# Constant rows of K for the score matmul: filled by DMA from a small tile instead of GpSimd memsets, with the Pool, SP and PE waits and the order of the DVE statistics adjusted

A Trainium2 kernel in raw Bass, reviewed for correctness before it was run.

## The reference

~~~python
import numpy as np
import jax
import jax.numpy as jnp
def _softmax(x, axis=-1):
    return jax.nn.softmax(x, axis=axis)
def _gelu(x):
    return jax.nn.gelu(x, approximate=True)
def _silu(x):
    return jax.nn.silu(x)
def _sigmoid(x):
    return jax.nn.sigmoid(x)
def _layernorm(x, axis=-1, eps=1e-05):
    m = jnp.mean(x, axis=axis, keepdims=True)
    v = jnp.var(x, axis=axis, keepdims=True)
    return (x - m) / jnp.sqrt(v + eps)
def _scatter_add(tgt, idx, src, axis=0):
    return tgt.at[idx].add(src)
def _segment_sum(src, seg, n):
    return jax.ops.segment_sum(src, seg, n)
kernel_name = 'mk_seq_preln_d1_jaxref_r4_7a21b0'
def setup_inputs(seed: int=0):
    np.random.seed(seed)
    _w = jnp.asarray
    def _L0_attn_setup():
        import jax, jax.numpy as jnp
        import numpy as np
        N_EMBD = 256
        N_HEAD = 16
        HEAD = N_EMBD // N_HEAD
        key = jax.random.key(seed)
        ks = jax.random.split(key, 6)
        B, S = (4, 512)
        scale = 1.0 / np.sqrt(N_EMBD)
        return {'x': jax.random.normal(ks[0], (B, S, N_EMBD), dtype=jnp.float32), 'Wq': jax.random.normal(ks[1], (N_EMBD, N_EMBD), dtype=jnp.float32) * scale, 'Wk': jax.random.normal(ks[2], (N_EMBD, N_EMBD), dtype=jnp.float32) * scale, 'Wv': jax.random.normal(ks[3], (N_EMBD, N_EMBD), dtype=jnp.float32) * scale, 'Wo': jax.random.normal(ks[4], (N_EMBD, N_EMBD), dtype=jnp.float32) * scale, 'bo': jnp.zeros((N_EMBD,), dtype=jnp.float32)}
    _L0_attn_in = _L0_attn_setup()
    def _L0_ffn_setup():
        import jax, jax.numpy as jnp
        import numpy as np
        INT8_MAX = 127.0
        def _absmax_scale(x, axes):
            amax = jnp.max(jnp.abs(x), axis=axes, keepdims=True)
            return jnp.maximum(amax, 1e-12) / INT8_MAX
        key = jax.random.key(seed)
        k1, k2 = jax.random.split(key)
        lhs = jax.random.normal(k1, (4, 2048, 256), dtype=jnp.float32)
        rhs = jax.random.normal(k2, (256, 256), dtype=jnp.float32)
        return {'lhs': lhs, 'rhs': rhs}
    _L0_ffn_in = _L0_ffn_setup()
    _d = {'L0_attn_x': _L0_attn_in['x'], 'L0_attn_Wq': _L0_attn_in['Wq'], 'L0_attn_Wk': _L0_attn_in['Wk'], 'L0_attn_Wv': _L0_attn_in['Wv'], 'L0_attn_Wo': _L0_attn_in['Wo'], 'L0_attn_bo': _L0_attn_in['bo'], 'L0_ffn_rhs': _L0_ffn_in['rhs']}
    _x0 = _d['L0_attn_x']
    _d['L0_attn_x'] = jax.random.normal(jax.random.fold_in(jax.random.key(seed), 1), (4, 2048, 256), dtype=_x0.dtype)
    del _x0
    return _d
def reference(L0_attn_x, L0_attn_Wq, L0_attn_Wk, L0_attn_Wv, L0_attn_Wo, L0_attn_bo, L0_ffn_rhs):
    def _L0_attn_ref(x, Wq, Wk, Wv, Wo, bo):
        import jax, jax.numpy as jnp
        import numpy as np
        N_EMBD = 256
        N_HEAD = 16
        HEAD = N_EMBD // N_HEAD
        B, S, _ = x.shape
        def split_heads(t):
            return t.reshape(B, S, N_HEAD, HEAD).transpose(0, 2, 1, 3)
        q = split_heads(x @ Wq)
        k = split_heads(x @ Wk)
        v = split_heads(x @ Wv)
        scores = jnp.einsum('bhqd,bhkd->bhqk', q, k) * HEAD ** (-0.5)
        causal = jnp.tril(jnp.ones((S, S), dtype=bool))
        scores = jnp.where(causal, scores, -jnp.inf)
        weights = jax.nn.softmax(scores, axis=-1)
        out = jnp.einsum('bhqk,bhkd->bhqd', weights, v)
        out = out.transpose(0, 2, 1, 3).reshape(B, S, N_EMBD)
        return out @ Wo + bo
    def _L0_ffn_ref(lhs, rhs):
        import jax, jax.numpy as jnp
        import numpy as np
        INT8_MAX = 127.0
        def _absmax_scale(x, axes):
            amax = jnp.max(jnp.abs(x), axis=axes, keepdims=True)
            return jnp.maximum(amax, 1e-12) / INT8_MAX
        lhs_scale = _absmax_scale(lhs, (2,))
        rhs_scale = _absmax_scale(rhs, (0,))
        q_lhs = jnp.clip(jnp.round(lhs / lhs_scale), -INT8_MAX, INT8_MAX).astype(jnp.int8)
        q_rhs = jnp.clip(jnp.round(rhs / rhs_scale), -INT8_MAX, INT8_MAX).astype(jnp.int8)
        acc = jax.lax.dot_general(q_lhs, q_rhs, (((2,), (0,)), ((), ())), preferred_element_type=jnp.int32)
        return acc.astype(jnp.float32) * lhs_scale * rhs_scale
    x = L0_attn_x
    x = x + _L0_attn_ref(_layernorm(x, axis=-1), L0_attn_Wq, L0_attn_Wk, L0_attn_Wv, L0_attn_Wo, L0_attn_bo)
    x = x + _L0_ffn_ref(_layernorm(x, axis=-1), L0_ffn_rhs)
    return x
_drawn_inputs = setup_inputs
def setup_inputs(seed=0):
    import zlib
    import numpy as np
    out = dict(_drawn_inputs(seed))
    spreads = {'L0_attn_bo': (0.0, 0.1)}
    factors = {}
    for name, (base, spread) in spreads.items():
        noise = np.random.default_rng([zlib.crc32(name.encode()), seed]).standard_normal(out[name].shape)
        drawn = base * np.exp(spread * noise) if base else spread * noise
        out[name] = jnp.asarray(drawn.astype(out[name].dtype))
    for name, factor in factors.items():
        out[name] = (out[name] * factor).astype(out[name].dtype)
    return out
~~~

## The kernel before

This version passed the check below.

Parts that the change does not touch are left out, as marked.

~~~python
import concourse.bass as bass
from concourse import mybir
from contextlib import ExitStack
F32 = mybir.dt.float32
F16 = mybir.dt.float16
BF16 = mybir.dt.bfloat16
I32 = mybir.dt.int32
ALU = mybir.AluOpType
ACT = mybir.ActivationFunctionType
AX = mybir.AxisListType
B, S, D = 4, 2048, 256
H, DH = 16, 16
P = 128
CH = 512
NCH = S // CH
NC = B * NCH
TPC = CH // P
KC = D // P
G = 4
NG = H // G
ITS = B * NG
NT = S // P
VW = 288
VS = DH + 1
HROWS = 3 * DH
MPARTS = 2
SROWS = HROWS + MPARTS
HALF = 64
PARTS = 3
NEG = -3.0e38
EPS = 1e-5
MAGIC = 12582912.0
SCALE = float(DH) ** -0.5
WBOUND = 16.0
ONE = 32768.0
EXPONENT = 0x7F800000
TERMS = ((0, 0), (1, 0), (0, 1))
def steps_of_iteration():
    steps = []
    for c in reversed(range(NCH)):
        first = TPC * c
        steps += [(c, [(kb, 0, CH)]) for kb in range(first + 1)]
        steps += [(c, [(first + 1, 0, CH - P), (first + 3, CH - P, P)]), (c, [(first + 2, 0, CH // 2)])]
    return steps
STEPS = steps_of_iteration()
NSTEP = len(STEPS)
WIDE = [sum(n for _, _, n in parts) for _, parts in STEPS]
ON_DIAGONAL = [0, 1, 3, 2]
LAG = 3
PRING = 4
def value_blocks(k):
    _, parts = STEPS[k]
    if parts[0][2] == CH:
        return [(parts[0][0], at, at, CH // 2) for at in (0, CH // 2)]
    return [(kb, at, CH - n, n) for kb, at, n in parts]
def kinds_of_iteration():
    out = []
# ... lines 58 to 64 left out
KINDS = kinds_of_iteration()
DIAG = [([(0, 3, 0)], [384]), ([(1, 3, 0)], [384]), ([(0, 1, 0), (1, 1, 256)], [128, 384]),
# ... lines 67 to 69 left out
def order_of_turns():
    turns, tail = [], []
    for it in range(ITS):
        turns += [(it, kind) for kind in (KINDS if it else sorted(KINDS, key=lambda kind: max(chunks_of(kind))))]
        tail.append(len(turns))
        turns.append((it, None))
    return turns, tail
TURNS, TAIL = order_of_turns()
BEGUN = TAIL[0] + 1 + 12
RING = 3
ENDS = [k for k in range(NSTEP) if k + 1 == NSTEP or STEPS[k + 1][0] != STEPS[k][0]]
VALUES = [value_blocks(k) for k in range(NSTEP)]
BEFORE = (
# ... lines 83 to 92 left out
AHEAD = 9
def issued_before(field):
    total, out = 0, []
    for row in BEFORE:
        total += row[field]
        out.append(total)
    return out
BLOCKS = [(k, block) for k in range(NSTEP) for block in range(len(VALUES[k]))]
BEHIND_SCORES = sum(len(VALUES[k]) for k in range(NSTEP - LAG, NSTEP))
assert sum(row[0] + row[2] for row in BEFORE) == TAIL[1] - TAIL[0] and sum(row[1] for row in BEFORE) == len(BLOCKS)
def turns_until(it, pair):
    front, back = issued_before(0), issued_before(2)
# ... lines 105 to 109 left out
def build(nc, x, Wq, Wk, Wv, Wo, bo, Wf, out):
    x_t = x.rearrange("b s d -> (b s) d")
    out_t = out.rearrange("b s d -> (b s) d")
    def dram(name, shape, dt):
        return nc.dram_tensor(name, shape, dt, kind="Internal").ap()
    qk_d = [dram(n, (B * H, 2, DH, S), F16) for n in ("q_parts", "k_parts")]
    u_d = dram("unnormalised", (ITS * G, 32, S), F32)
    r_d = dram("inverse_sums", (ITS * G, S), F32)
    o_d = dram("normalised", (WHOLE * G, DH, S), F32)
    with ExitStack() as ctx:
        PS = ctx.enter_context(nc.psum_tensor("psum", [P, 8, 512], F32))
        identf = ctx.enter_context(nc.sbuf_tensor("identf", [P, P], F32))
        identb = ctx.enter_context(nc.sbuf_tensor("identb", [P, P], BF16))
        identh = ctx.enter_context(nc.sbuf_tensor("identh", [P, P], F16))
        maskid = ctx.enter_context(nc.sbuf_tensor("maskid", [P, 2, P], BF16))
        mask = ctx.enter_context(nc.sbuf_tensor("mask", [P, 2, P], BF16))
        eps = ctx.enter_context(nc.sbuf_tensor("eps", [P, 1], F32))
        scale = ctx.enter_context(nc.sbuf_tensor("score_scale", [P, 1], F32))
        F = last_phase_buffers(nc, ctx)
        F.vback = ctx.enter_context(nc.sbuf_tensor("f_vback", [P, KC], F32))
        with ExitStack() as inner:
            A = attention_buffers(nc, inner)
            M = max_pass_buffers(nc, inner)
            project(nc, x_t, Wq, Wk, Wv, qk_d, PS, identf, identb, identh, maskid, mask, eps, scale, A, M, F)
            attend(nc, x_t, qk_d, u_d, r_d, o_d, out_t, PS, identf, identb, identh, maskid, mask, eps, scale, Wo, bo, Wf, A, M, F)
class Attention:
    pass
def attention_buffers(nc, ctx):
    A = Attention()
    A.Q = [ctx.enter_context(nc.sbuf_tensor(f"Q{p}", [P, 2, S], F16)) for p in range(2)]
    A.K = [ctx.enter_context(nc.sbuf_tensor(f"K{p}", [P, 2, S], F16)) for p in range(2)]
    A.V = ctx.enter_context(nc.sbuf_tensor("V", [P, B * NT, VW], F32))
    A.chunk_in = [[ctx.enter_context(nc.semaphore(f"chunk_in{p}{c}")) for c in range(NCH)] for p in range(2)]
    A.stored = [ctx.enter_context(nc.semaphore(f"stored{s}")) for s in range(2)]
    A.STORES = 16 * 2 * 2 * KC
    A.LOADS = 8
    return A
def load_attention(sp, A, qk_d, it, c):
    p = it % 2
    cols = slice(c * CH, (c + 1) * CH)
    for st, i, both, once in ((A.Q[p], 0, 0, 2 * DH), (A.K[p], 1, DH, 0)):
        heads = qk_d[i][it * G:(it + 1) * G]
        for half in range(2):
            of = heads[half::2, :, :, cols]
            at = half * HALF
            sp.dma_start(st[at + both:at + both + 2 * DH, :, cols],
                         of.rearrange("h p d t -> (p d) h t")).then_inc(A.chunk_in[p][c], 16)
            sp.dma_start(st[at + once:at + once + DH, :, cols],
                         of[:, 0].rearrange("h d t -> d h t")).then_inc(A.chunk_in[p][c], 16)
def max_rows(sp, Q, M, it):
    sp.wait_ge(M.mT_ready, it + 1)
    for i in range(MPARTS):
        for half in range(2):
            row = half * HALF + HROWS + i
            at = i * G * NT + half * 2 * NT
            sp.dma_start(Q[it % 2][row:row + 1, :, :].rearrange("p h (q n) -> p (h q) n", n=P),
                         M.mT[at:at + 2 * NT, :]).then_inc(M.mrows_in, 16)
class MaxPass:
    pass
def max_pass_buffers(nc, ctx):
    M = MaxPass()
    M.pmax = ctx.enter_context(nc.sbuf_tensor("pmax", [P, 2, 2, NT, 4], F32))
    M.pblk = ctx.enter_context(nc.sbuf_tensor("pblk", [P, 2, 2, NCH, 4], F32))
    M.negm = ctx.enter_context(nc.sbuf_tensor("negm", [P, G * NT], F32))
    M.mparts = ctx.enter_context(nc.sbuf_tensor("mparts", [P, MPARTS, G * NT], F16))
    M.mT = ctx.enter_context(nc.sbuf_tensor("mT", [P, P], F16))
    M.mx_ready = ctx.enter_context(nc.semaphore("mx_ready"))
    M.mx_free = ctx.enter_context(nc.semaphore("mx_free"))
    M.comb = ctx.enter_context(nc.semaphore("comb"))
    M.mp_ready = ctx.enter_context(nc.semaphore("mp_ready"))
    M.mT_ready = ctx.enter_context(nc.semaphore("mT_ready"))
    M.mrows_in = ctx.enter_context(nc.semaphore("mrows_in"))
# ... lines 182 to 186 left out
def max_turn_on_pe(nc, pe, n, PS, A, M, identh, maskid, mask):
    Q, K, mx_ready, mx_free, MB = A.Q, A.K, M.mx_ready, M.mx_free, M.MB
    def max_bank(it, kind, half, bank):
        p, at = it % 2, half * HALF
        rows = slice(at, at + HROWS)
        if kind[0] == "off":
            _, pair, qt, kc = kind
            return nc.tensor.matmul(bank, Q[p][rows, pair, qt * P:(qt + 1) * P],
                                    K[p][rows, pair, kc * CH:(kc + 1) * CH], start=True, stop=True)
        _, a, u = kind
        segments, blocks = DIAG[u]
        for i in range(2):
            lo, mk = i * HALF, mask[at:at + HALF, i, i * HALF:P]
            if len(blocks) == 1:
                to = bank[:, blocks[0] + lo:blocks[0] + P]
            else:
# ... lines 203 to 205 left out
                to = to[:, :, blocks[0] - first + lo:blocks[0] - first + P]
                mk = mk.unsqueeze(1).to_broadcast([HALF, 2, P - lo])
            nc.tensor.matmul(to, maskid[at:at + HALF, i, :], mk, start=i == 0, stop=False,
                             skip_group_check=True)
        for j, (pair, t, col) in enumerate(segments):
            n = (t + 1) * P
            qt = a * TPC + t
            m = nc.tensor.matmul(bank[:, col:col + n], Q[p][rows, pair, qt * P:(qt + 1) * P],
                                 K[p][rows, pair, a * CH:a * CH + n], start=False,
                                 stop=j == len(segments) - 1, skip_group_check=True)
        return m
# ... lines 217 to 220 left out
    if kind is None:
        pe.wait_ge(M.mp_ready, it + 1)
        nc.tensor.transpose(PS[:, at, :].bitcast(F16)[:, 0:P],
                            M.mparts[:].rearrange("p x q -> p (x q)"), identh[:]).then_inc(mx_ready, 1)
        return
# ... lines 226 to 231 left out
def combine_maxima(nc, dve, it, M):
# ... lines 233 to 241 left out
    dve.wait_ge(comb, it * COMB + 2)
    nc.vector.tensor_scalar(mparts[:, 0, :], negm[:], 1.0 / ONE, None, ALU.mult).then_inc(comb, 1)
    dve.wait_ge(comb, it * COMB + 3)
    nc.vector.scalar_tensor_tensor(out=mparts[:, 1, :], in0=negm[:], scalar=1.0 / ONE, in1=mparts[:, 0, :],
                                   op0=ALU.mult, op1=ALU.subtract).then_inc(M.mp_ready, 1)
def take_maxima(nc, dve, it, PS, M):
# ... lines 248 to 250 left out
    dve.wait_ge(M.mx_ready, n + 1)
    nc.vector.tensor_copy(M.mT[:], PS[:, M.MB + 2 * (n % 2), :].bitcast(F16)[:, 0:P]).then_inc(M.mx_free, 1)
    dve.wait_ge(M.mx_free, n + 1)
    dve.sem_inc(M.mT_ready, 1)
# ... lines 255 to 278 left out
def last_phase_buffers(nc, ctx):
    def sb(name, shape, dt=F32):
        return ctx.enter_context(nc.sbuf_tensor("f_" + name, shape, dt))
    F = LastPhase()
# ... lines 283 to 287 left out
    F.xs = [sb(f"x{s}", [P, TPC, D]) for s in range(4)]
    F.us = [sb(f"us{s}", [P, KC, CH]) for s in range(4)]
    F.rs = [sb(f"rs{s}", [P, KC, CH]) for s in range(4)]
    F.x_in = [ctx.enter_context(nc.semaphore(f"f_x_in{s}")) for s in range(4)]
    F.group_u, F.group_r = (F.rs[s][:].rearrange("p k n -> p (k n)") for s in range(2))
    F.group_in, F.group_ready, F.group_out = (ctx.enter_context(nc.semaphore(n)) for n in
# ... lines 294 to 298 left out
ORDER = list(range(NC - NCH)) + list(reversed(range(NC - NCH, NC)))
WHOLE = ITS - NG
READY = NC - NCH
UNITS, DELAY, UNDER = 6, 3, 14
PERIODS = NC + DELAY + 2
ADDED = 0
INSIDE, BEHIND = (0, 1, 2, 3, 4, 5), (1, 5, 0, 2, 3, 4)
# ... lines 306 to 308 left out
def load_heads(sp, F, u_d, r_d, j, o, first, heads):
    s, b, c = j % 4, ORDER[j] // NCH, ORDER[j] % NCH
    rows = slice(first * DH, (first + heads) * DH)
    src = slice(b * H + o * (P // DH) + first, b * H + o * (P // DH) + first + heads)
    sp.dma_start(F.us[s][rows, o, :], u_d[src, 0:DH, c * CH:(c + 1) * CH]).then_inc(F.x_in[s], 16)
    inverses = r_d[src, c * CH:(c + 1) * CH].unsqueeze(1).to_broadcast([heads, DH, CH])
    sp.dma_start(F.rs[s][rows, o, :], inverses).then_inc(F.x_in[s], 16)
def load_last_phase(sp, F, x_t, u_d, r_d, o_d, j):
    s, b, c = j % 4, ORDER[j] // NCH, ORDER[j] % NCH
    for o in range(KC):
        if j < READY:
            src = slice(b * H + o * (P // DH), b * H + (o + 1) * (P // DH))
            sp.dma_start(F.us[s][:, o, :], o_d[src, :, c * CH:(c + 1) * CH]).then_inc(F.x_in[s], 16)
        else:
            load_heads(sp, F, u_d, r_d, j, o, 0, P // DH - (G if o + 1 == KC else 0))
    sp.dma_start(F.xs[s][:], x_t[ORDER[j] * CH:(ORDER[j] + 1) * CH, :]
                 .rearrange("(t p) d -> p t d", p=P)).then_inc(F.x_in[s], 16)
def loaded(j):
# ... lines 327 to 330 left out
def load_group(sp, F, u_d, r_d, gi):
    for half in range(2):
        rows, cols = slice(half * HALF, (half + 1) * HALF), slice(half * S // 2, (half + 1) * S // 2)
        heads = slice(gi * G, (gi + 1) * G)
        sp.dma_start(F.group_u[rows, :], u_d[heads, 0:DH, cols]).then_inc(F.group_in, 16)
        inverses = r_d[heads, cols].unsqueeze(1).to_broadcast([G, DH, S // 2])
        sp.dma_start(F.group_r[rows, :], inverses).then_inc(F.group_in, 16)
def store_group(sp, F, o_d, gi):
    sp.wait_ge(F.group_ready, gi + 1)
    for half in range(2):
        rows, cols = slice(half * HALF, (half + 1) * HALF), slice(half * S // 2, (half + 1) * S // 2)
        sp.dma_start(o_d[gi * G:(gi + 1) * G, :, cols], F.group_u[rows, :]).then_inc(F.group_out, 16)
def constants(nc, pool, identf, identb, identh, maskid, mask, eps, c_set, c_done):
    nc.gpsimd.memset(eps[:], EPS).then_inc(c_done, 1)
    for m in (identf, identh, identb, maskid, mask):
        nc.gpsimd.memset(m[:], 0.0).then_inc(c_set, 1)
    for k, m in enumerate((identf, identh, identb)):
        pool.wait_ge(c_set, k + 1)
        nc.gpsimd.affine_select(out=m[:], in_=m[:], compare_op=ALU.not_equal, fill=1.0, base=0,
                                pattern=[[-1, P]], channel_multiplier=1).then_inc(c_done, 1)
    pool.wait_ge(c_set, 5)
    for half in range(2):
        rows = slice(half * HALF, (half + 1) * HALF)
        pool.wait_ge(c_done, 4 + 4 * half)
        for i in range(2):
            nc.gpsimd.affine_select(out=maskid[rows, i, :], in_=maskid[rows, i, :],
                                    compare_op=ALU.not_equal, fill=1.0, base=i * HALF,
                                    pattern=[[-1, P]], channel_multiplier=1).then_inc(c_done, 1)
            nc.gpsimd.affine_select(out=mask[rows, i, :], in_=mask[rows, i, :], compare_op=ALU.is_ge,
                                    fill=NEG, base=i * HALF, pattern=[[-1, P]],
                                    channel_multiplier=1).then_inc(c_done, 1)
    pool.wait_ge(c_done, 12)
def project(nc, x_t, Wq, Wk, Wv, qk_d, PS, identf, identb, identh, maskid, mask, eps, scale, A, M, F):
    ctx = ExitStack()
    with ctx:
        def sb(name, shape, dt=F32):
            return ctx.enter_context(nc.sbuf_tensor(name, shape, dt))
        def sem(name):
            return ctx.enter_context(nc.semaphore(name))
        xs, xn = F.xs[0:2], F.xs[2:4]
        xp = [F.us[s][:].rearrange("p k n -> p (k n)").bitcast(F16).rearrange("p (i t d) -> p i t d", i=2, t=TPC)
              for s in range(2)]
        xT = [F.rs[s][:].rearrange("p k n -> p (k n)").bitcast(F16).rearrange("p (i k n) -> p i k n", i=2, k=KC)
              for s in range(2)]
        w = [sb(f"w{n}", [P, KC, D]) for n in "qkv"]
        wp = [sb(f"wp{n}", [P, 2, KC, D], F16) for n in "qkv"]
        vT = sb("vT", [P, 2, KC, D], F16)
        cmax, cinv = sb("v_cmax", [P, KC]), sb("v_cinv", [P, KC])
        nmean = [sb(f"nmean{s}", [P, TPC]) for s in range(2)]
        stats = [sb(f"stats{s}", [P, TPC, 6]) for s in range(2)]
        mv = [sb(f"mv{s}", [P, TPC, 2]) for s in range(2)]
        std = [sb(f"std{s}", [P, TPC]) for s in range(2)]
        rstd = [sb(f"rstd{s}", [P, TPC]) for s in range(2)]
        part = [[sb(f"part{s}{i}", [P, 2 * KC, CH], F16) for i in range(2)] for s in range(2)]
        wmax = sb("wmax_qk", [P, 2])
        gmax = sb("gmax", [2, 1])
        gpow = sb("gpow", [2, 1])
        gdiag = sb("gdiag", [2, 2])
        ones2 = sb("ones2", [2, P])
        wpow = sb("wpow", [P, 2])
        winv = sb("winv_qk", [P, 2])
        c_set, c_done = sem("c_set"), sem("c_done")
        w_in = sem("w_in")
        wv_in = sem("wv_in")
        x_in = [sem(f"x_in{s}") for s in range(2)]
        fixed = sem("fixed")
        pmax_set = sem("pmax_set")
        wmax_ready = sem("wmax_ready")
        wmaxT = sem("wmaxT")
        pow_ready = sem("pow_ready")
        pow_spread = sem("pow_spread")
        w_step = sem("w_step")
        w_scaled = sem("w_scaled")
        vT_raw = sem("vT_raw")
# ... lines 405 to 408 left out
        xh_ready = sem("xh_ready")
        xl_ready = sem("xl_ready")
        stats_done = sem("stats_done")
        var_ready = sem("var_ready")
# ... lines 413 to 423 left out
        QK = 2 * KC
        PLACES, FIRST, COMBINE = 6, 2, NC - 2
        block = ctx.enter_context(nc.Block())
        def turns_at(n, place):
            def share(first, last, at, places):
                return range(first + at * (last - first) // places, first + (at + 1) * (last - first) // places)
            at = (n - FIRST) * PLACES + place
            before = (COMBINE - FIRST) * PLACES
            if 0 <= at < before:
                return share(0, TAIL[0], at, before)
            if at >= before + 3:
                return share(TAIL[0] + 1, BEGUN, at - before - 3, (NC - COMBINE) * PLACES - 3)
            return range(0)
        @block.sync
        def _(sp):
            def load(n):
                sp.dma_start(xs[n % 2][:], x_t[n * CH:(n + 1) * CH, :]
                             .rearrange("(t p) d -> p t d", p=P)).then_inc(x_in[n % 2], 16)
            load(0)
            for t, src, there in zip(w, (Wq, Wk, Wv), (w_in, w_in, wv_in)):
                sp.dma_start(t[:], src.rearrange("(k p) n -> p k n", p=P)).then_inc(there, 16)
            load(1)
            for n in range(NC):
                b, c, s = n // NCH, n % NCH, n % 2
                if n == 0:
                    sp.wait_ge(xn_ready, 2)
                    load(2)
                for i in range(2):
                    sp.wait_ge(lo_ready, n * QK + KC * (i + 1))
                    for p in range(2):
                        for o in range(KC):
                            heads = slice(b * H + o * (P // DH), b * H + (o + 1) * (P // DH))
                            sp.dma_start(qk_d[i][heads, p, :, c * CH:(c + 1) * CH],
                                         part[s][p][:, i * KC + o, :]).then_inc(stored[s], 16)
                    if n == COMBINE and i == 0:
                        max_rows(sp, A.Q, M, 0)
                if n + 3 < NC:
                    sp.wait_ge(xn_ready, 2 * n + 4)
                    load(n + 3)
                if n < NCH:
                    if n == 0:
                        sp.wait_ge(fixed, 2)
                    sp.wait_ge(stored[s], (n // 2 + 1) * STORES)
                    load_attention(sp, A, qk_d, 0, n)
                elif n < 2 * NCH:
                    if n == NCH:
                        sp.wait_ge(fixed, 6)
                    load_attention(sp, A, qk_d, 1, 2 * NCH - 1 - n)
        @block.gpsimd
        def _(pool):
            def constant_rows(k):
                for half in range(2):
                    rows = slice(half * HALF + 32, (half + 1) * HALF)
                    nc.gpsimd.memset(k[rows, :, :], ONE).then_inc(fixed, 1)
            def normalise(n):
                s = n % 2
                pool.wait_ge(rstd_ready, n + 1)
                pool.wait_ge(xn_ready, 2 * n)
                pool.wait_ge(xl_ready, 2 * n - 2)
                for t in range(TPC):
                    i = nc.gpsimd.tensor_scalar(xn[s][:, t, :], xs[s][:, t, :], nmean[s][:, t:t + 1],
                                                rstd[s][:, t:t + 1], ALU.add, ALU.mult)
                    if t % 2 == 1:
                        i.then_inc(xn_ready, 1)
            def low_rows(n):
                s = n % 2
                for half in range(2):
                    at = slice(2 * half, 2 * half + 2)
                    pool.wait_ge(xh_ready, 2 * n + half + 1)
                    if n >= 2 and half == 0:
                        pool.wait_ge(tposed, n - 1)
                    nc.gpsimd.tensor_tensor(xp[s][:, 1, at, :], xn[s][:, at, :], xp[s][:, 0, at, :],
                                            ALU.subtract).then_inc(xl_ready, 1)
            constants(nc, pool, identf, identb, identh, maskid, mask, eps, c_set, c_done)
            low_rows(0)
            pool.wait_ge(xl_ready, 2)
            constant_rows(A.K[0])
            pool.wait_ge(fixed, 2)
            low_rows(1)
            nc.gpsimd.memset(A.V[:, :, H * VS:VW], 0.0).then_inc(fixed, 1)
            nc.gpsimd.memset(A.V[:, :, 0:H * VS].rearrange("p k (h e) -> p k h e", e=VS)[:, :, :, DH], 1.0
                             ).then_inc(fixed, 1)
            pool.wait_ge(fixed, 4)
            normalise(2)
            low_rows(2)
            pool.wait_ge(xl_ready, 6)
            constant_rows(A.K[1])
            pool.wait_ge(fixed, 6)
            for n in range(3, NC):
                normalise(n)
                low_rows(n)
        @block.vector
        def _(dve):
            def statistics(n):
                s = n % 2
                dve.wait_ge(x_in[s], (n // 2 + 1) * 16)
                if n >= 2:
                    dve.wait_ge(xn_ready, 2 * n - 2)
                for t in range(TPC):
                    i = nc.vector.bn_stats(stats[s][:, t, :], xs[s][:, t, :])
                i.then_inc(stats_done, 1)
            def variance(n):
                s = n % 2
                dve.wait_ge(stats_done, n + 1)
                for t in range(TPC):
                    i = nc.vector.bn_aggr(mv[s][:, t, :], stats[s][:, t, :])
                i.then_inc(var_ready, 1)
            def one_over_std(n):
                dve.wait_ge(std_ready, n + 1)
                nc.vector.tensor_scalar(nmean[n % 2][:], mv[n % 2][:, :, 0], -1.0, None, ALU.mult)
                nc.vector.reciprocal(rstd[n % 2][:], std[n % 2][:]).then_inc(rstd_ready, 1)
            def normalise(n):
                s = n % 2
                dve.wait_ge(rstd_ready, n + 1)
# ... lines 538 to 542 left out
            def low_part(n, j):
# ... lines 544 to 547 left out
                nc.vector.tensor_tensor(part[s][1][:, j], PS[:, j, :], part[s][0][:, j],
                                        ALU.subtract).then_inc(lo_ready, 1)
            def turns(n, place):
                for i in turns_at(n, place):
                    max_turn_on_dve(nc, dve, i, PS, M)
# ... lines 553 to 615 left out
            one_over_std(0)
            normalise(0)
            scale_weights()
            statistics(1)
            variance(1)
            dve.wait_ge(pmax_set, 1)
            one_over_std(1)
            normalise(1)
            for n in range(NC):
                low_part(n, 0)
                turns(n, 0)
                low_part(n, 1)
                turns(n, 1)
                low_part(n, 2)
                turns(n, 2)
                low_part(n, 3)
                if n == 0:
                    scale_value_weight()
                if n + 2 < NC:
                    statistics(n + 2)
                turns(n, 3)
                if n + 2 < NC:
                    variance(n + 2)
                turns(n, 4)
                if n + 2 < NC:
                    one_over_std(n + 2)
                turns(n, 5)
        @block.scalar
        def _(act):
            def root(n):
                s = n % 2
                act.wait_ge(var_ready, n + 1)
                nc.scalar.activation(std[s][:], mv[s][:, :, 1], ACT.Sqrt, bias=eps[:, 0:1]).then_inc(std_ready, 1)
            def high_rows(n, half):
                s, at = n % 2, slice(2 * half, 2 * half + 2)
                act.wait_ge(xn_ready, 2 * n + half + 1)
                if n >= 2 and half == 0:
                    act.wait_ge(tposed, n - 1)
                nc.scalar.copy(xp[s][:, 0, at, :], xn[s][:, at, :]).then_inc(xh_ready, 1)
            def take_xT(n):
# ... lines 656 to 658 left out
                for i in range(2):
                    nc.scalar.copy(xT[n % 2][:, i].rearrange("p k t -> p (k t)"),
                                   PS[:, i, :].bitcast(F16)).then_inc(xT_ready, 1)
            act.wait_ge(c_done, 1)
            root(0)
# ... lines 664 to 669 left out
            for n in range(NC):
# ... lines 671 to 678 left out
                if n + 1 < NC:
                    take_xT(n + 1)
                    if n == 0:
                        act.wait_ge(vT_back, 1)
                        nc.scalar.copy(wp[2][:].rearrange("p i k c -> p (i k c)"),
                                       PS[:, 7, :].bitcast(F16)).then_inc(wv_ready, 1)
                else:
                    nc.scalar.preload_act_table_set("natural_log_exp_and_others")
# ... lines 687 to 695 left out
        def _(pe):
            def turns(n, place):
                for i in turns_at(n, place):
                    max_turn_on_pe(nc, pe, i, PS, A, M, identh, maskid, mask)
                if n == COMBINE and place == 2:
                    max_turn_on_pe(nc, pe, TAIL[0], PS, A, M, identh, maskid, mask)
            def transpose(n):
                s = n % 2
                pe.wait_ge(xl_ready, 2 * n + 2)
                if n >= 1:
                    pe.wait_ge(lo_ready, (n - 1) * QK + 2)
                for i in range(2):
                    for f in range(KC):
                        for t in range(TPC):
                            at = (f * TPC + t) * P
                            m = nc.tensor.transpose(PS[:, i, :].bitcast(F16)[:, at:at + P],
                                                    xp[s][:, i, t, f * P:(f + 1) * P], identh[:])
                m.then_inc(tposed, 1)
            def value_weight(back):
# ... lines 715 to 722 left out
                for i in range(2):
                    for k in range(KC):
                        for o in range(KC):
                            at = ((i * KC + k) * KC + o) * P
                            m = nc.tensor.transpose(PS[:, 7, :].bitcast(F16)[:, at:at + P],
                                                    vT[:, i, o, k * P:(k + 1) * P], identh[:])
                m.then_inc(vT_back, 1)
# ... lines 730 to 774 left out
def attend(nc, x_t, qk_d, u_d, r_d, o_d, out_t, PS, identf, identb, identh, maskid, mask, eps, scale, Wo, bo, Wf, A, M, F):
    ctx = ExitStack()
    SN, sums, inv = F.SN, F.sums, F.inv
    with ctx:
        def sb(name, shape, dt=F32):
            return ctx.enter_context(nc.sbuf_tensor(name, shape, dt))
        def sem(name):
            return ctx.enter_context(nc.semaphore(name))
# ... lines 783 to 840 left out
        PIECES = [((NCH - 1 - i) * CH, CH) for i in range(NCH)]
        YB, TB, ZB = M.MB, M.MB + 2, M.MB + 2
# ... lines 843 to 860 left out
        SB, UB, MB = 0, RING, M.MB
        NS = G * NSTEP
# ... lines 863 to 956 left out
        def _(pe):
            def scores(it, k, pair):
                c, parts = STEPS[k]
                for half in range(2):
# ... lines 961 to 964 left out
                    for j, (kb, at, n) in enumerate(parts):
                        m = nc.tensor.matmul(PS[:, SB + i % RING, at:at + n],
                                             K[it % 2][rows, pair, kb * P:(kb + 1) * P],
                                             Q[it % 2][rows, pair, (c + 1) * CH - n:(c + 1) * CH], start=j == 0,
                                             stop=j == len(parts) - 1, skip_group_check=True)
                    m.then_inc(s_ready, 1)
# ... lines 971 to 1054 left out
            for it in range(ITS):
                if it + 1 == ITS:
                    pe.wait_ge(mx_free, len(TURNS))
                    for c in range(NCH):
                        pe.wait_ge(chunk_in[it % 2][c], (it // 2 + 1) * (16 * LOADS))
                for k in range(NSTEP):
                    if it + 1 == ITS and k in (0, 2):
                        ffn_weight(k // 2)
                    for pair in range(2):
                        front, back = turns_until(it, 2 * k + pair)
                        for n in range(turn, front):
                            max_turn_on_pe(nc, pe, n, PS, A, M, identh, maskid, mask)
                        for n in range(block, blocks_until(it, 2 * k + pair)):
                            values(n // len(BLOCKS), *BLOCKS[n % len(BLOCKS)])
                        for n in range(max(turn, front), back):
                            max_turn_on_pe(nc, pe, n, PS, A, M, identh, maskid, mask)
                        turn, block = max(turn, back), max(block, blocks_until(it, 2 * k + pair))
                        if k == 0 and pair == 0:
                            pe.wait_ge(mrows_in, (it + 1) * MROWS)
                        scores(it, k, pair)
                        if it + 1 == ITS:
                            for p, u in units_at(2 * k + pair):
                                unit(p, u)
            for n in range(block, ITS * len(BLOCKS)):
                values(n // len(BLOCKS), *BLOCKS[n % len(BLOCKS)])
            for p in range(UNDER, PERIODS):
                for u in BEHIND:
                    unit(p, u)
        @block.scalar
        def _(act):
            by = nc.scalar.alloc_register("score_scale")
            nc.scalar.reg_load(by, scale[0:1, 0:1].bitcast(I32))
            def take(it, ci):
                n = it * NCH + ci
                act.wait_ge(p_free, it * NSTEP + ENDS[ci] + 1)
                if n >= 2:
                    act.wait_ge(u_stored[ci % 2], n // 2 * 16)
# ... lines 1092 to 1143 left out
            for p in range(UNDER, PERIODS):
                for u in (0, 1, 2, 3):
                    unit(p, u)
        @block.gpsimd
        def _(pool):
            def bias_parts():
                nc.gpsimd.memset(F.ones3[:], 1.0).then_inc(bo_parts, 1)
                pool.wait_ge(w_in, 48)
                for o in range(KC):
                    nc.gpsimd.tensor_scalar(wo[:, o, :], wo[:, o, :], F.vback[:, o:o + 1], 1.0, ALU.mult,
                                            ALU.mult).then_inc(wo_scaled, 1)
                for h in range(2):
                    nc.gpsimd.tensor_copy(bo_row[:, 0, h, :], bo_in[:]).then_inc(bo_parts, 1)
                pool.wait_ge(bo_parts, 3)
                nc.gpsimd.tensor_tensor(bo_rest[:], bo_in[:], bo_row[:, 0, 0, :], ALU.subtract).then_inc(bo_parts, 1)
                pool.wait_ge(bo_parts, 4)
                for h in range(2):
                    nc.gpsimd.tensor_copy(bo_row[:, 1, h, :], bo_rest[:]).then_inc(bo_parts, 1)
                pool.wait_ge(bo_parts, 6)
                for h in range(2):
                    nc.gpsimd.tensor_tensor(bo_row[:, 2, h, :], bo_rest[:], bo_row[:, 1, h, :],
                                            ALU.subtract).then_inc(bo_parts, 1)
            def divide(j):
                pool.wait_ge(x_in[j % 4], loaded(j))
                nc.gpsimd.tensor_tensor(us[j % 4][:], us[j % 4][:], rs[j % 4][:], ALU.mult).then_inc(oT_ready, 1)
            def normalise_group(gi):
                pool.wait_ge(F.group_in, (gi + 1) * 64)
                nc.gpsimd.tensor_tensor(F.group_u, F.group_u, F.group_r, ALU.mult).then_inc(F.group_ready, 1)
            def residual(j):
                pool.wait_ge(z_taken, 2 * j + 2)
                nc.gpsimd.tensor_tensor(tmp[j % 2][:], tmp[j % 2][:], x1[j % 4][:], ALU.add).then_inc(yo_ready, 1)
            def unit(p, third):
                if third == (0 if p < READY else 2) and READY <= p + 1 < UNDER:
# ... lines 1177 to 1182 left out
            for it in range(ITS):
                if it == 1:
                    bias_parts()
                for k, (c, parts) in enumerate(STEPS):
# ... lines 1187 to 1191 left out
                    if parts[0][0] < TPC * c:
                        continue
                    pool.wait_ge(exp_done, it * NS + G * k + G)
                    for _, at, _ in parts:
                        d = prob[(it * NSTEP + k) % PRING][:, :, at:at + P]
# ... lines 1197 to 1202 left out
        def _(dve):
# ... lines 1204 to 1247 left out
            def variance(j):
# ... lines 1249 to 1251 left out
                i.then_inc(var_ready, 1)
            def normalise(j):
                dve.wait_ge(rstd_ready, j + 1)
                for t in range(TPC):
# ... lines 1256 to 1330 left out
_INS = ['L0_attn_x', 'L0_attn_Wq', 'L0_attn_Wk', 'L0_attn_Wv', 'L0_attn_Wo', 'L0_attn_bo', 'L0_ffn_rhs']
def kernel(**inputs):
# ... lines 1333 to 1338 left out
    for name in _INS:
        a = _np.ascontiguousarray(inputs[name])
        arrays[f"in_{name}"] = a
        args.append(nc.dram_tensor(f"in_{name}", a.shape, _mybir.dt.from_np(a.dtype), kind="ExternalInput").ap())
    out = nc.dram_tensor("out_0", (B, S, D), F32, kind="ExternalOutput").ap()
# ... lines 1344 to 1347 left out
~~~

## The change

Two rows per half of each K buffer hold the constant 32768 that multiplies the max rows of Q. GpSimd used to fill them with large memsets over rows 32 to 63, which the K loads had to wait for. The new version sets a [2, 512] tile once and lets SP spread it over exactly rows 48 and 49 of each half by broadcast DMA, and PE waits once for those DMAs before the first scores. This frees GpSimd for normalisation, and the DVE statistics move behind the fourth group of max turns.

~~~diff
--- before.py
+++ after.py
@@ -142,8 +142,10 @@
     A.chunk_in = [[ctx.enter_context(nc.semaphore(f"chunk_in{p}{c}")) for c in range(NCH)] for p in range(2)]
     A.stored = [ctx.enter_context(nc.semaphore(f"stored{s}")) for s in range(2)]
     A.STORES = 16 * 2 * 2 * KC
     A.LOADS = 8
+    A.k_rows = ctx.enter_context(nc.semaphore("k_rows"))
+    A.K_ROWS = 2 * 2 * 16
     return A
 def load_attention(sp, A, qk_d, it, c):
     p = it % 2
     cols = slice(c * CH, (c + 1) * CH)
@@ -382,8 +384,9 @@
         std = [sb(f"std{s}", [P, TPC]) for s in range(2)]
         rstd = [sb(f"rstd{s}", [P, TPC]) for s in range(2)]
         part = [[sb(f"part{s}{i}", [P, 2 * KC, CH], F16) for i in range(2)] for s in range(2)]
         wmax = sb("wmax_qk", [P, 2])
+        kconst = sb("kconst", [MPARTS, CH], F16)
         gmax = sb("gmax", [2, 1])
         gpow = sb("gpow", [2, 1])
         gdiag = sb("gdiag", [2, 2])
         ones2 = sb("ones2", [2, P])
@@ -442,8 +445,15 @@
             load(0)
             for t, src, there in zip(w, (Wq, Wk, Wv), (w_in, w_in, wv_in)):
                 sp.dma_start(t[:], src.rearrange("(k p) n -> p k n", p=P)).then_inc(there, 16)
             load(1)
+            sp.wait_ge(fixed, 1)
+            for k in A.K:
+                for half in range(2):
+                    row = half * HALF + HROWS
+                    sp.dma_start(k[row:row + MPARTS, :, :].rearrange("p h (a n) -> p (h a) n", n=CH),
+                                 kconst[:].unsqueeze(1).to_broadcast([MPARTS, 2 * S // CH, CH])
+                                 ).then_inc(A.k_rows, 16)
             for n in range(NC):
                 b, c, s = n // NCH, n % NCH, n % 2
                 if n == 0:
                     sp.wait_ge(xn_ready, 2)
@@ -460,22 +470,14 @@
                 if n + 3 < NC:
                     sp.wait_ge(xn_ready, 2 * n + 4)
                     load(n + 3)
                 if n < NCH:
-                    if n == 0:
-                        sp.wait_ge(fixed, 2)
                     sp.wait_ge(stored[s], (n // 2 + 1) * STORES)
                     load_attention(sp, A, qk_d, 0, n)
                 elif n < 2 * NCH:
-                    if n == NCH:
-                        sp.wait_ge(fixed, 6)
                     load_attention(sp, A, qk_d, 1, 2 * NCH - 1 - n)
         @block.gpsimd
         def _(pool):
-            def constant_rows(k):
-                for half in range(2):
-                    rows = slice(half * HALF + 32, (half + 1) * HALF)
-                    nc.gpsimd.memset(k[rows, :, :], ONE).then_inc(fixed, 1)
             def normalise(n):
                 s = n % 2
                 pool.wait_ge(rstd_ready, n + 1)
                 pool.wait_ge(xn_ready, 2 * n)
@@ -494,23 +496,17 @@
                         pool.wait_ge(tposed, n - 1)
                     nc.gpsimd.tensor_tensor(xp[s][:, 1, at, :], xn[s][:, at, :], xp[s][:, 0, at, :],
                                             ALU.subtract).then_inc(xl_ready, 1)
             constants(nc, pool, identf, identb, identh, maskid, mask, eps, c_set, c_done)
+            nc.gpsimd.memset(kconst[:], ONE).then_inc(fixed, 1)
+            pool.wait_ge(fixed, 1)
             low_rows(0)
-            pool.wait_ge(xl_ready, 2)
-            constant_rows(A.K[0])
-            pool.wait_ge(fixed, 2)
             low_rows(1)
             nc.gpsimd.memset(A.V[:, :, H * VS:VW], 0.0).then_inc(fixed, 1)
             nc.gpsimd.memset(A.V[:, :, 0:H * VS].rearrange("p k (h e) -> p k h e", e=VS)[:, :, :, DH], 1.0
                              ).then_inc(fixed, 1)
-            pool.wait_ge(fixed, 4)
-            normalise(2)
-            low_rows(2)
-            pool.wait_ge(xl_ready, 6)
-            constant_rows(A.K[1])
-            pool.wait_ge(fixed, 6)
-            for n in range(3, NC):
+            pool.wait_ge(fixed, 3)
+            for n in range(2, NC):
                 normalise(n)
                 low_rows(n)
         @block.vector
         def _(dve):
@@ -630,12 +626,11 @@
                 turns(n, 2)
                 low_part(n, 3)
                 if n == 0:
                     scale_value_weight()
+                turns(n, 3)
                 if n + 2 < NC:
                     statistics(n + 2)
-                turns(n, 3)
-                if n + 2 < NC:
                     variance(n + 2)
                 turns(n, 4)
                 if n + 2 < NC:
                     one_over_std(n + 2)
@@ -1069,8 +1064,10 @@
                         for n in range(max(turn, front), back):
                             max_turn_on_pe(nc, pe, n, PS, A, M, identh, maskid, mask)
                         turn, block = max(turn, back), max(block, blocks_until(it, 2 * k + pair))
                         if k == 0 and pair == 0:
+                            if it == 0:
+                                pe.wait_ge(A.k_rows, A.K_ROWS)
                             pe.wait_ge(mrows_in, (it + 1) * MROWS)
                         scores(it, k, pair)
                         if it + 1 == ITS:
                             for p, u in units_at(2 * k + pair):
~~~

## The check

The check is the build for the chip, then a run in the instruction-level simulator with its race detector on. The run must end, and the outputs must be finite and agree with the reference within bounds. The ways it can end:

A. it passes
B. a data race: two accesses to the same memory (SBUF, PSUM or DRAM) that nothing orders, a PSUM bank conflict among them
C. a semaphore race: a wait that different increments can meet, or an increment or clear that is not ordered with a wait and can change what the wait sees
D. deadlock or hang: instructions wait on each other for ever, whether the build finds the cycle, the simulator stops, or the run times out
E. NaN or inf turns up in an output or on the way
F. wrong values: finite, but they differ from the reference by more than the check allows
G. a read of memory that was never written or still holds another tile's data, or an access out of bounds
H. the build refuses the kernel: no space, an operand or instruction that the hardware rules do not allow, or a check of the builder such as low-precision accumulation
I. the chip stops the program with an error

## The review, before the run

**K constant rows, coverage.**
- `HROWS` is 48, so the DMAs write rows 48–49 and 112–113 of both K buffers.
- The destination `"p h (a n) -> p (h a) n"` is [2, 8, 512]: h steps 2048 and a steps 512 four times, so they merge. `max_rows` uses the same form.
- The source `kconst[:].unsqueeze(1).to_broadcast([MPARTS, 2 * S // CH, CH])` is [2, 8, 512] with a zero step in the middle. The Trainium skill's page "DMA: Bandwidth & Descriptors" allows a source to repeat. Dim 0 alone steps partitions on both sides.
- Both sides are F16, so nothing is cast, and 32768 fits.

**Rows no longer set.**
- The old memset covered rows 32–63. `load_attention` writes rows 0–47 of K (`once` 0–15, `both` 16–47).
- Max turns read `slice(at, at + HROWS)`. The score slice is elided, but `SROWS` is 50, and no code shown writes Q rows 50–63. The old kernel therefore could not have read past row 49 without a read of memory that was never written.
- Later K loads never touch rows 48–49, so the constants last through all iterations.

**Race between fill and loads.** Partitions are disjoint, so dropping `sp.wait_ge(fixed, 2)` and `sp.wait_ge(fixed, 6)` is sound. Max turns in `project` read only rows guarded by `chunk_in`.

**Semaphore `k_rows`.** Four DMAs add 16 each, giving 64, and `K_ROWS` is 2·2·16 = 64. PE waits for the full total before `scores(0, 0, 0)`, so no partial count can satisfy it. The same wait covers K[1], and PE is in order afterwards.

**Semaphore `fixed`.**
- It now ends at 3: kconst, then the two V memsets.
- `pool.wait_ge(fixed, 1)` stands before the V memsets, so only the kconst memset can meet SP's wait for 1.
- `pool.wait_ge(fixed, 3)` is reachable. The waits for 2, 4 and 6 that are shown are all gone. A surviving wait above 3 in an elided line would hang; none is visible.

**Deadlock at the start.** SP issues `load(0)`, the weights and `load(1)` before waiting on `fixed`. Pool reaches the kconst memset after `constants`, which waits only on its own semaphores. No cycle.

**Pool order.**
- `low_rows(0)` and `low_rows(1)` use different `xp` and `xn` slots.
- `normalise(2)` waits for `xl_ready` 2, and `normalise(3)` waits for `xl_ready` 4 and `xn_ready` 6. These are the general loop's guards, and they protect `xn` without the removed waits.

**DVE reorder.** `statistics(n + 2)` signals only `stats_done`, and only `variance` on DVE waits for it. `variance` already came after `turns(n, 3)`, so no other engine sees a new dependency. The back-to-back pair keeps `dve.wait_ge(stats_done, n + 1)`. `xs` is not reloaded until `normalise` of that chunk has signalled `xn_ready`.

**Least trusted place: the lifetime of `kconst`.**
- It lives in `project`'s stack, while its DMAs are awaited only in `attend`, and only by PE. An `attend` buffer on the same bytes needs an edge from the DMA read.
- With stack placement, the buffers before it are w 6144, wp 6144, vT 2048, about 500 of small tiles and part 16384. That puts kconst near bytes 31.3–32.3 K of the region.
- `prob` has four slots. If they are [P, 4, 512] F32, as the F32 V operand suggests, they take 32 KiB.
- A, M, the constants and the visible F buffers take about 156 KiB of roughly 208 usable, the figure on the skill's page "SBUF — State Buffer". At most about 20 KiB of other buffers can stand before `prob`, so kconst falls inside `prob`.
- ACT writes `prob` only after `s_ready`, which PE signals after `pe.wait_ge(A.k_rows, A.K_ROWS)`. That orders the reuse.
- The layout is elided, so some risk stays. Older `part` stores cross the same boundary and passed.

**Space.** kconst adds 1 KiB to `project`, about 188 KiB with what is visible. `attend` is probably the larger phase.

**Numerics.** The constants and the products are unchanged.

Chances: A 86, B 6, C 1, D 2, E 0.5, F 1, G 1, H 2, I 0.5.

Forecast: A.

## The result

The version passed the check. It also gave the right result on a Trainium2 chip.

## Which parts matter

Each of these was run through the same check:

- the change without its part at lines 464 to 470 (from `if n == 0:`) of the kernel before: deadlocked ("DeadlockException: Deadlock detected! / simulate(): machine quiescent with 42 timeline(s) still parked — deadlock: /   core 0 I-1324: parked on SemWait { wait: SyncWait { sync_type: semaphore, id: 146, ant_name: Some("var_ready"), wait_mode: sem_ge_imm, wait_value: Some(9), wait_reg: None }, receive_overhead_ns: 8 }")

## Why

**The old SP waits and the count of `fixed`.** This is the one place that a run isolates. After the change Pool raises `fixed` three times: once for `kconst` and once for each of the two V memsets. `pool.wait_ge(fixed, 3)` matches that.

The run without the edit at lines 464 to 470 keeps `sp.wait_ge(fixed, 2)` and `sp.wait_ge(fixed, 6)`. The first can be met, but the second never can. It deadlocked with a timeline parked on `var_ready` at 9. In code order:
- In SP's trip n = 4 the stores are issued, then `load(7)`, and then comes the wait for 6. `load(8)` belongs to trip 5, behind that wait.
- In DVE's trip n = 6, `statistics(8)` needs `x_in[0]` at (8 // 2 + 1) · 16 = 80. Loads 0, 2, 4 and 6 give 64, so `variance(8)` is never reached.
- On ACT, `root(8)` waits for `var_ready` at 8 + 1 = 9, and only eight variances have run.

So ACT waits for DVE, DVE for SP's load, and SP for memsets that no longer exist. The printed wait value fits this count. Only one of the 42 parked timelines is quoted, so the DVE and SP links come from the code.

**Fill against K loads.** Those waits could go because the overlap that needed them is gone. The old memset covered rows 32–63 of each half, and `load_attention` writes K rows 0–47. The new DMAs write `row = half * HALF + HROWS`, rows 48–49 and 112–113 only. A DMA fill still starting at row 32 would write rows the loads also write (not run).

**`kconst` before its readers.** `sp.wait_ge(fixed, 1)` precedes the four DMAs. `pool.wait_ge(fixed, 1)` stands before the V memsets, so only the `kconst` memset can raise the count to 1.

**Constant rows before the scores.** Four DMAs add 64 to `k_rows`, and `pe.wait_ge(A.k_rows, A.K_ROWS)` asks for 2 · 2 · 16 = 64 before `scores(0, 0, 0)`. A smaller total could be met while one DMA was still landing (not run). Max turns stop at `HROWS`, so they need no such wait. Later K loads leave the rows alone, so one fill serves every iteration.

**Pool order.** The removed `xl_ready` waits stood before the old K memsets. The guards inside `normalise` are unchanged: `normalise(2)` waits for `xn_ready` 4 and `xl_ready` 2. `low_rows(0)` has then read `xn[0]`, and ACT's copies finished before it through `xh_ready`.

**DVE order.** `statistics` now follows `turns(n, 3)`. In the code shown its signal feeds only `variance`, which already stood there, and `dve.wait_ge(stats_done, n + 1)` still separates the two.

**Not settled.** The address of `kconst` and what `attend` places over it are left out. The pass shows that no unordered reuse was found, not which edge orders it. The score row slice is also left out; the pass shows that rows 50–63, no longer set, cause no failing read. The new waits and the DVE move were not tested by leaving them out.

## On a chip

The chip run also gave the right result, so the real order of DMA completions did no visible harm there; a right result does not show that every order is safe. The Trainium skill's page "DMA: Bandwidth & Descriptors" says that DMAs in flight on one semaphore can meet an intermediate count before the data of one of them has landed; the code avoids this by waiting for the full 64. Nothing shown measures whether the change is faster.

## The review in hindsight

The forecast was right. The deciding step was counting `fixed` afresh: "It now ends at 3", together with the remark that a surviving wait above 3 would hang. The run that kept `sp.wait_ge(fixed, 6)` confirmed it with a deadlock. The second deciding step was comparing rows 48–49 with rows 0–47 and so calling the removal of both SP waits sound; the full version passed without them.

The place it trusted least, the lifetime of `kconst` across the two phases, was argued from an estimated layout because the `attend` buffers are left out. The pass fits its argument but does not confirm that `kconst` lies inside `prob`. The review marked that as open, and no real flaw shows.

## What to carry to other kernels

When a change moves work off an engine, recount every semaphore that work used to raise and look for waits on the old totals on all engines; here one surviving wait for 6 on a count that ends at 3 stops the machine. The wait quoted in the deadlock message may be several links from the wait that can never be met, so follow the counts back to that one. When several DMAs that nothing orders among themselves share one semaphore, check that the wait asks for the sum of all of them that may be in flight on it.
